# Clearing of the adjacency staging slots on ScalarE in the narrow path, with one more range test behind the wide flag

A Trainium2 kernel in raw Bass, reviewed for correctness before it was run.

## The reference

~~~python
import numpy as np
import jax
import jax.numpy as jnp
def _softmax(x, axis=-1):
    return jax.nn.softmax(x, axis=axis)
def _gelu(x):
    return jax.nn.gelu(x, approximate=True)
def _silu(x):
    return jax.nn.silu(x)
def _sigmoid(x):
    return jax.nn.sigmoid(x)
def _layernorm(x, axis=-1, eps=1e-05):
    m = jnp.mean(x, axis=axis, keepdims=True)
    v = jnp.var(x, axis=axis, keepdims=True)
    return (x - m) / jnp.sqrt(v + eps)
def _scatter_add(tgt, idx, src, axis=0):
    return tgt.at[idx].add(src)
def _segment_sum(src, seg, n):
    return jax.ops.segment_sum(src, seg, n)
kernel_name = 'mk_gnn_resnorm_d2_gnn_r32_e9491b'
def setup_inputs(seed: int=0):
    np.random.seed(seed)
    _w = jnp.asarray
    def _rec_inputs():
        import jax
        import jax.numpy as jnp
        _gk = jax.random.key(seed)
        x = -0.000202 + 1 * jax.random.normal(jax.random.fold_in(_gk, 1), (3125, 128), jnp.float32)
        _s = jax.random.randint(jax.random.fold_in(_gk, 2), (25000,), 0, 3125, jnp.int32)
        _d = jax.random.randint(jax.random.fold_in(_gk, 3), (25000,), 0, 3125, jnp.int32)
        _loop = jnp.arange(3125, dtype=jnp.int32)
        src = jnp.concatenate([_s, _d, _loop])
        dst = jnp.concatenate([_d, _s, _loop])
        _o = jnp.argsort(dst, stable=True)
        src = src[_o]
        dst = dst[_o]
        edge_attr_128 = -8.513e-05 + 0.999844 * jax.random.normal(jax.random.fold_in(_gk, 12), (53125, 128), jnp.float32)
        edge_type_32 = jax.random.randint(jax.random.fold_in(_gk, 13), (53125,), 0, 32, jnp.int32)
        edge_weight1 = jax.random.uniform(jax.random.fold_in(_gk, 14), (53125, 1), jnp.float32, 0.0, 0.999998)
        return (x, src, dst, edge_attr_128, edge_type_32, edge_weight1)
    x, src, dst, edge_attr_128, edge_type_32, edge_weight1 = _rec_inputs()
    def _L0_gnn_setup():
        import jax, jax.numpy as jnp
        import numpy as np
        N_NODES = 50000
        N_EDGES = 15625
        IN_FEAT = 128
        OUT_FEAT = 128
        NUM_RELS = 32
        NUM_BASES = 8
        key = jax.random.key(seed)
        ks = jax.random.split(key, 8)
        h = jax.random.normal(ks[0], (N_NODES, IN_FEAT), dtype=jnp.float32)
        src = jax.random.randint(ks[1], (N_EDGES,), 0, N_NODES, dtype=jnp.int32)
        dst = jax.random.randint(ks[2], (N_EDGES,), 0, N_NODES, dtype=jnp.int32)
        etype = jax.random.randint(ks[3], (N_EDGES,), 0, NUM_RELS, dtype=jnp.int32)
        norm = jax.random.uniform(ks[4], (N_EDGES, 1), dtype=jnp.float32)
        weight = jax.random.normal(ks[5], (NUM_BASES, IN_FEAT, OUT_FEAT), dtype=jnp.float32) * 0.05
        w_comp = jax.random.normal(ks[6], (NUM_RELS, NUM_BASES), dtype=jnp.float32) * 0.3
        bias_param = jax.random.normal(ks[7], (OUT_FEAT,), dtype=jnp.float32) * 0.05
        return {'h': h, 'src': src, 'dst': dst, 'etype': etype, 'norm': norm, 'weight': weight, 'w_comp': w_comp, 'bias_param': bias_param}
    _L0_gnn_all = _L0_gnn_setup()
    _L0_gnn_in = {k: v for k, v in _L0_gnn_all.items() if k in ('weight', 'w_comp', 'bias_param')}
    del _L0_gnn_all
    def _L1_gnn_setup():
        import jax, jax.numpy as jnp
        import numpy as np
        N_NODES = 50000
        N_EDGES = 20000
        EMB = 128
        BN_EPS = 1e-05
        key = jax.random.key(seed)
        ks = jax.random.split(key, 8)
        node_feat = jax.random.normal(ks[0], (N_NODES, EMB), dtype=jnp.float32)
        edge_feat = jax.random.normal(ks[1], (N_EDGES, EMB), dtype=jnp.float32)
        src = jax.random.randint(ks[2], (N_EDGES,), 0, N_NODES, dtype=jnp.int64)
        dst = jax.random.randint(ks[3], (N_EDGES,), 0, N_NODES, dtype=jnp.int64)
        eps = jnp.zeros((1,), dtype=jnp.float32)
        W1 = jax.random.normal(ks[4], (EMB, 2 * EMB), dtype=jnp.float32) * (1.0 / np.sqrt(EMB))
        b1 = jnp.zeros((2 * EMB,), dtype=jnp.float32)
        gamma = jnp.ones((2 * EMB,), dtype=jnp.float32)
        beta = jnp.zeros((2 * EMB,), dtype=jnp.float32)
        W2 = jax.random.normal(ks[5], (2 * EMB, EMB), dtype=jnp.float32) * (1.0 / np.sqrt(2 * EMB))
        b2 = jnp.zeros((EMB,), dtype=jnp.float32)
        return {'node_feat': node_feat, 'edge_feat': edge_feat, 'src': src, 'dst': dst, 'eps': eps, 'W1': W1, 'b1': b1, 'gamma': gamma, 'beta': beta, 'W2': W2, 'b2': b2}
    _L1_gnn_all = _L1_gnn_setup()
    _L1_gnn_in = {k: v for k, v in _L1_gnn_all.items() if k in ('eps', 'W1', 'b1', 'gamma', 'beta', 'W2', 'b2')}
    del _L1_gnn_all
    return {'x': x, 'src': src, 'dst': dst, 'edge_attr_128': edge_attr_128, 'edge_type_32': edge_type_32, 'edge_weight1': edge_weight1, 'L0_gnn_weight': _L0_gnn_in['weight'], 'L0_gnn_w_comp': _L0_gnn_in['w_comp'], 'L0_gnn_bias_param': _L0_gnn_in['bias_param'], 'L1_gnn_eps': _L1_gnn_in['eps'], 'L1_gnn_W1': _L1_gnn_in['W1'], 'L1_gnn_b1': _L1_gnn_in['b1'], 'L1_gnn_gamma': _L1_gnn_in['gamma'], 'L1_gnn_beta': _L1_gnn_in['beta'], 'L1_gnn_W2': _L1_gnn_in['W2'], 'L1_gnn_b2': _L1_gnn_in['b2']}
def reference(x, src, dst, edge_attr_128, edge_type_32, edge_weight1, L0_gnn_weight, L0_gnn_w_comp, L0_gnn_bias_param, L1_gnn_eps, L1_gnn_W1, L1_gnn_b1, L1_gnn_gamma, L1_gnn_beta, L1_gnn_W2, L1_gnn_b2):
    import jax
    import jax.numpy as jnp
    def _L0_gnn_ref(h, src, dst, etype, norm, weight, w_comp, bias_param):
        import jax, jax.numpy as jnp
        import numpy as np
        N_NODES = 50000
        N_EDGES = 15625
        IN_FEAT = 128
        OUT_FEAT = 128
        NUM_RELS = 32
        NUM_BASES = 8
        hsrc = h[src]
        coef = w_comp[etype]
        msg = jnp.zeros((hsrc.shape[0], weight.shape[2]), dtype=h.dtype)
        for b in range(weight.shape[0]):
            msg = msg + hsrc @ weight[b] * coef[:, b][:, None]
        msg = msg * norm
        node_repr = jax.ops.segment_sum(msg, dst, num_segments=h.shape[0])
        node_repr = node_repr + bias_param
        return jax.nn.relu(node_repr)
    def _L1_gnn_ref(node_feat, edge_feat, src, dst, eps, W1, b1, gamma, beta, W2, b2):
        import jax, jax.numpy as jnp
        import numpy as np
        N_NODES = 50000
        N_EDGES = 20000
        EMB = 128
        BN_EPS = 1e-05
        msg = node_feat[src] + edge_feat
        neigh = jax.ops.segment_sum(msg, dst, num_segments=node_feat.shape[0])
        rst = (1.0 + eps[0]) * node_feat + neigh
        h = rst @ W1 + b1
        mean = jnp.mean(h, axis=0)
        var = jnp.var(h, axis=0)
        h = (h - mean) * jax.lax.rsqrt(var + BN_EPS) * gamma + beta
        h = jax.nn.relu(h)
        out = h @ W2 + b2
        return out
    x = _layernorm(x + _L0_gnn_ref(x, src, dst, edge_type_32, edge_weight1, L0_gnn_weight, L0_gnn_w_comp, L0_gnn_bias_param), axis=-1)
    x = _layernorm(x + _L1_gnn_ref(x, edge_attr_128, src, dst, L1_gnn_eps, L1_gnn_W1, L1_gnn_b1, L1_gnn_gamma, L1_gnn_beta, L1_gnn_W2, L1_gnn_b2), axis=-1)
    return x
_drawn_inputs = setup_inputs
def setup_inputs(seed=0):
    import zlib
    import numpy as np
    out = dict(_drawn_inputs(seed))
    spreads = {'L1_gnn_b1': (0.0, 0.1),
     'L1_gnn_gamma': (1.0, 0.2),
     'L1_gnn_beta': (0.0, 0.1),
     'L1_gnn_b2': (0.0, 0.1)}
    factors = {}
    for name, (base, spread) in spreads.items():
        noise = np.random.default_rng([zlib.crc32(name.encode()), seed]).standard_normal(out[name].shape)
        drawn = base * np.exp(spread * noise) if base else spread * noise
        out[name] = jnp.asarray(drawn.astype(out[name].dtype))
    for name, factor in factors.items():
        out[name] = (out[name] * factor).astype(out[name].dtype)
    return out
~~~

## The kernel before

This version passed the check below.

Parts that the change does not touch are left out, as marked.

~~~python
from contextlib import ExitStack
import concourse.bass as bass
from concourse import mybir
F32 = mybir.dt.float32
F16 = mybir.dt.float16
BF16 = mybir.dt.bfloat16
I32 = mybir.dt.int32
ALU = mybir.AluOpType
ACT = mybir.ActivationFunctionType
AX_X = mybir.AxisListType.X
AX_XY = mybir.AxisListType.XY
ENGINE = mybir.EngineType
P = 128
WIN = 20
FRONT = 12
SHIFT = 5
BACK = WIN - SHIFT
GROUP = 8
UNIT = 2
RING = 4
PAIR = 2
KEYRING = 6
SLOTS = 4
SPREAD = 144
SPAN = 132
BLOCK = 2
CHUNK = 512
LN_EPS = 1e-5
BN_EPS = 1e-5
def gnn_resnorm_kernel(nc, x, src, dst, edge_attr, etype, norm, weight, w_comp, bias0,
                       eps, w1, b1, gamma, beta, w2, b2, out):
    N, F = x.shape
    E = src.shape[0]
    B = weight.shape[0]
    R = w_comp.shape[0]
    H = w1.shape[1]
    assert F == P and H == 2 * P and R == 32
    T = -(-E // P)
    U = T // UNIT
    GU = GROUP // UNIT
    COUPLES = U // 2
    FRESH = E - (T - 1) * P
    TQ = T // 4
    assert T == 4 * TQ and T % (GROUP * RING) == 0 and 0 < FRESH <= P
    GROUPS = T // GROUP
    NP = N + WIN - 1
    WIDE = 125
    WIDES = -(-N // WIDE)
    assert WIDES * WIDE <= NP and 4 * WIDE <= 512
    CHUNKS = N // CHUNK
    REST = N - CHUNKS * CHUNK
    CT = CHUNK // P
    assert CHUNKS % 2 == 0 and 0 < REST <= P
    QUADS = TQ // 4
    STEPS = QUADS // 2
    EVEN = N // 16 * 16
    MOST = TQ // 16 * 16
    assert TQ == 8 * STEPS and 0 < MOST < TQ - 1 and EVEN < N and 32 * B <= 512
    HIGHS = -(-N // P)
    KEYS = HIGHS * WIN
    FAR = 4096.0
    PAIRS = GROUPS // PAIR
    BLOCKS = PAIRS // BLOCK
    PITCH = HIGHS * BACK + 1
    assert SHIFT <= FRONT <= BACK and PITCH % 2 == 0
    assert PAIR * GROUP * P <= 2048 and KEYS <= 512 and FAR > KEYS and BLOCKS % 2 == 1
    PU = PAIR * GU
    RU = RING * GU
# ... lines 69 to 71 left out
    LOOPED = CHUNKS - 1
    SIDES = 6
# ... lines 74 to 80 left out
    FIRST = [-(-(done_unit(k) + 4) // 2) * 2 for k in range(LOOPED)]
    BACK_AT, ROOT_AT, TURN_AT, KEEP_AT = 6, 11, 15, 16
    STRIDE = done_unit(1) - done_unit(0)
    assert FIRST[-1] + 20 < U and all(done_unit(k) == done_unit(0) + k * STRIDE for k in range(LOOPED))
    NEARS, FARS, COEFS = 2, 2, 5
    RUN_TILES = CT * SPREAD
    FREE_COEF = -(-RUN_TILES // (GROUP * B))
    LEAD = 3
# ... lines 89 to 114 left out
                    used[place] = w
                    break
        return runs, reached
    RUNS, REACHED = plan_runs()
    NRUNS = len(RUNS)
    RUN_AT = {run[0]: n for n, run in enumerate(RUNS)}
    LAST_RUNS = [(b, REACHED[b] * CT) for b in range(BLOCKS)]
    FILLS = [(b, first, LOOPED * CT) for b, first in LAST_RUNS if first < LOOPED * CT]
    LOAD_ORDER = [b for b, _, _ in FILLS] + [b for b in range(BLOCKS) if REACHED[b] == LOOPED]
    FINALS = FILLS + [(b, LOOPED * CT, HIGHS) for b in range(BLOCKS)]
    FINAL_BANKS = (7, 3, 4, 6, 5, 1)
    LATE_CHUNKS = ((CHUNKS - 1, CHUNK), (CHUNKS, REST))
    ALL_CHUNKS = tuple((k, CHUNK) for k in range(CHUNKS)) + ((CHUNKS, REST),)
    OUT_BANKS = (4, 5, 6, 7, 2, 3, 0)
    SHARED = (2, 4)
    def run_bank(n):
        return 6 + (RUNS[n][0] + 1) % 2
    def runs_before(w):
        return sum(run[0] < w for run in RUNS)
    def run_uses(n):
        return [m for m in range(n) if RUNS[m][4] == RUNS[n][4]]
    assert HIGHS * SPREAD % GROUP == 0
    adjacency = nc.dram_tensor("adjacency", (P, PAIRS, HIGHS * SPREAD), F16, kind="Internal").ap()
    x1_table = nc.dram_tensor("x1_table", (N, F), F32, kind="Internal").ap()
    with ExitStack() as ctx:
        def sb(name, shape, dt=F32):
            return ctx.enter_context(nc.sbuf_tensor(name, shape, dt))
        def sem(name):
            return ctx.enter_context(nc.semaphore(name))
        attrs = sb("attrs", [P, 2 * GROUP, F])
        weighted_flat = sb("weighted", [P, 2 * GROUP * B * WIN])
        WIDTHS, STARTS, KEY_WIDTHS = (WIN, BACK), (0, SHIFT), (FRONT, BACK)
        HALF = GROUP // 2
        def weighted_tiles(s, i):
            lo = s * HALF * B * sum(WIDTHS) + i * HALF * B * WIDTHS[0]
            return weighted_flat[:, lo:lo + HALF * B * WIDTHS[i]].rearrange("p (t b n) -> p t b n", b=B, n=WIDTHS[i])
        rows_a = attrs[0:TQ, :, :].rearrange("p (i q) f -> p i q f", q=4)
        rows_b = weighted_flat[0:TQ, :].rearrange("p (i q f) -> p i q f", q=4, f=F)
        src_rows, high_rows, dst_rows = rows_a[:, 0].bitcast(I32), rows_a[:, 1].bitcast(I32), rows_a[:, 2].bitcast(I32)
        srcf_rows, dstf_rows, rel_rows, norm_rows, key_rows = rows_a[:, 3], rows_b[:, 0], rows_b[:, 1], rows_b[:, 2], rows_b[:, 3]
        base_col = sb("base_col", [TQ, 2])
        start_col = sb("start_col", [TQ, 4])
        reach_col = sb("reach_col", [TQ, 2, 4])
        beyond = sb("beyond", [TQ, 8])
        ones_col = sb("ones_col", [TQ, 1])
        high_col = sb("high_col", [TQ, 2])
        src_i = sb("src_i", [P, T], I32)
        rel_t = sb("rel_t", [P, T])
        norm_t = sb("norm_t", [P, T])
        key_t = sb("key_t", [P, T])
        base_row = sb("base_row", [1, GROUPS, 2, GU], I32)
        extremes = sb("extremes", [1, 1])
        wide_flag = sb("wide_flag", [1, 1], I32)
        coef = sb("coef", [P, T, B])
        coef_flat = coef[:, :, :].rearrange("p t b -> p (t b)")
        adj_flat = sb("adj_flat", [P, 2 * HIGHS * SPREAD], F16)
        assert 2 * HIGHS * SPREAD >= 20 * P + 2 * T + 32 * TQ
        adj_ring = adj_flat[:, 0:2 * HIGHS * SPREAD].rearrange("p (s n) -> p s n", s=2)
        assert B * WIDE <= B * F
        dst_t = adj_flat[:, 20 * P:20 * P + 2 * T].bitcast(F32)
        quad_hot = adj_flat[:, 0:16 * P].bitcast(BF16).rearrange("p (s e) -> p s e", s=4)
        quad_rows = adj_flat[0:TQ, 20 * P + 2 * T:20 * P + 2 * T + 32 * TQ]
        etype16_rows = adj_flat[0:TQ, 16 * P:20 * P].rearrange("p (q e) -> p q e", q=4)
        etype_rows = coef_flat[0:TQ, 0:4 * P].bitcast(I32).rearrange("p (q e) -> p q e", q=4)
        unit_row = coef_flat[0:1, 8 * P:8 * P + U]
        ranges = (U - 1, U - 1, U, U, LOOPED, 8, PAIRS)
        excess = [coef_flat[0:1, 10 * P + sum(ranges[:i]):10 * P + sum(ranges[:i + 1])] for i in range(len(ranges))]
        excess_row = coef_flat[0:1, 10 * P:10 * P + sum(ranges)]
        assert U <= 2 * P and 10 * P + sum(ranges) <= T * B
        etype_hot_flat = sb("etype_hot", [P, 26 * P])
        assert 26 * P >= N and 52 * P >= KEYRING * UNIT * PITCH
        relation_col = sb("relation_col", [P, 1])
        comp_diag = sb("comp_diag", [P, 4, B])
        comp_left = sb("comp_left", [P, 4, B])
        comp_parts = sb("comp_parts", [P, 3, 4 * B], BF16)
        ident = sb("ident", [P, P])
        ident16 = sb("ident16", [P, P], F16)
        iota_key = sb("iota_key", [P, PITCH], F16)
        iota_win = sb("iota_win", [P, WIN])
        iota_wide = sb("iota_wide", [P, WIDE])
        wide_starts = sb("wide_starts", [P, WIDES])
        iota_col = sb("iota_col", [P, 1])
        own_col = sb("own_col", [P, 1])
        zero_col = sb("zero_col", [P, 1])
        ln_eps_col = sb("ln_eps_col", [P, 1])
        bias0_col = sb("bias0_col", [P, 1])
        b1_col = sb("b1_col", [P, 2])
# ... lines 202 to 205 left out
        one_eps = sb("one_eps", [P, 1])
        sums_flat = sb("sums_flat", [P, (B + 1) * NP + SPREAD])
        sums = sums_flat[:, 0:(B + 1) * NP].rearrange("p (b n) -> p b n", n=NP)
        key_hot = etype_hot_flat[:, 0:KEYRING * UNIT * PITCH // 2].bitcast(F16).rearrange("p (s t n) -> p s t n", t=UNIT, n=PITCH)
        x1_t = sums[:, B - 1, 0:N]
        gathered_flat = sb("gathered_flat", [P, RING * GROUP * (F + P // 2)])
        gathered = gathered_flat[:, 0:RING * GROUP * F].rearrange("p (t f) -> p t f", f=F)
        LOW_AT = KEYRING * UNIT * PITCH // 2
# ... lines 214 to 216 left out
        LOW = RING * GROUP * F
        W_AT = LOW + T
        SIDE_AT = W_AT + B * F
        OUT_AT = SIDE_AT + SIDES * HIGHS // 2 + 1
# ... lines 221 to 251 left out
        LAST_TILES = HIGHS - (LOOPED - 1) * CT
        RUN_WIDTH, LAST_WIDTH = 2 * CT * SPREAD // 2, LAST_TILES * SPREAD // 2
# ... lines 254 to 287 left out
        psum = ctx.enter_context(nc.psum_tensor("psum", [P, 8, 512], F32))
# ... lines 289 to 294 left out
        def adj_counts(u):
            return adj_psum(u).rearrange("p (h n) -> p h n", n=WIN)
        def pair_counts(p):
            return adj_ring[:, p % 2, :].rearrange("p (h n) -> p h n", n=SPREAD)
        const_ready = sem("const_ready")
# ... lines 300 to 435 left out
        def _(sp):
            for s in range(2):
                sp.sem_inc(x1_out[s], 16)
            def load_rows(rows, ap, signal, spare=None):
# ... lines 440 to 447 left out
                else:
                    sp.dma_start(rows[TQ - 1:TQ, 3, P - FRESH:P],
                                 ap[E - FRESH:E].rearrange("(t e) -> t e", t=1)).then_inc(signal, 16)
                    sp.dma_start(rows[TQ - 1:TQ, 3, 0:P - FRESH].unsqueeze(2), spare).then_inc(signal, 16)
            load_rows(src_rows, src, src_in)
            load_rows(dst_rows, dst, rows_in, dst[E - FRESH:E - FRESH + 1].partition_broadcast(P - FRESH).unsqueeze(0))
# ... lines 454 to 463 left out
            with sp.If(wide < 1):
                def load_attrs(g):
                    if g >= 2:
                        sp.wait_ge(sums_mm, (g - 1) * GU // 2)
                    lo = g % 2 * GROUP
                    own = GROUP - 1 if g + 1 == GROUPS else GROUP
                    sp.dma_start(attrs[:, lo:lo + own, :],
                                 attr_tiles[:, g * GROUP:g * GROUP + own, :]).then_inc(attrs_in[g % 2], 16)
                    if own < GROUP:
                        sp.dma_start(attrs[:, lo + own, :], edge_attr[last_edges, :]).then_inc(attrs_in[g % 2], 16)
                def store_adjacency(p):
                    sp.wait_ge(counts_added, (p + 1) * (PU - 1))
                    sp.dma_start(adjacency[:, p:p + 1, :].rearrange("p g n -> p (g n)"),
                                 adj_ring[:, p % 2, :]).then_inc(adj_out[p % 2], 16)
                def load_rows_of_x(k):
                    if k < LOOPED:
                        sp.wait_ge(bases_mm, k + 1)
                    else:
                        sp.wait_ge(sums_mm, COUPLES - GU // 2)
                    target = chunk_row(1, k)
                    if k < CHUNKS:
# ... lines 485 to 489 left out
                def stored(b):
                    for i in range(2):
                        sp.wait_ge(adj_out[i], 16 * (b + 1))
                def load_run(n):
                    w, b, first, last, place, step = RUNS[n]
# ... lines 495 to 506 left out
                def load_last(b):
                    place = LOAD_ORDER.index(b)
                    stored(b)
                    if place < 4:
                        sp.wait_ge(x1_back, LOOPED)
                        sp.wait_ge(parts_ready, LOOPED)
                    elif place < 6:
                        sp.wait_ge(select_ready, GROUPS)
# ... lines 515 to 519 left out
                    else:
                        sp.wait_ge(sums_mm, COUPLES)
                    sp.dma_start(last_buffer(b), counts_of(b, LAST_RUNS[b][1], HIGHS)).then_inc(last_in[place], 16)
                load_attrs(0)
                load_attrs(1)
# ... lines 525 to 571 left out
            def store_out(k, n):
                if k in SHARED:
                    sp.wait_ge(out_shared, CT * (SHARED.index(k) + 1))
                else:
                    sp.wait_ge(out_ready, sum(len(tiles_of(size)) for c, size in ALL_CHUNKS[:k + 1] if c not in SHARED))
                sp.dma_start(rows_of(out, k, n), out_stage[:, k * CT:(k + 1) * CT, :] if n == CHUNK
                             else out_stage[0:n, k * CT, :]).then_inc(out_done, 16)
# ... lines 579 to 582 left out
        def _(pool):
# ... lines 584 to 588 left out
            IMPRECISE = dict(allow_small_or_imprecise_dtypes=True)
            nc.gpsimd.iota(iota_win[:, :], [[1, WIN]], base=0, channel_multiplier=0, **IMPRECISE).then_inc(const_ready, 1)
            nc.gpsimd.iota(iota_wide[:, :], [[1, WIDE]], base=0, channel_multiplier=0, **IMPRECISE).then_inc(const_ready, 1)
            nc.gpsimd.iota(wide_starts[:, :], [[WIDE, WIDES]], base=0, channel_multiplier=0, **IMPRECISE).then_inc(const_ready, 1)
# ... lines 593 to 598 left out
            nc.gpsimd.iota(iota_key[:, :], [[1, PITCH]], base=0, channel_multiplier=0, **IMPRECISE).then_inc(const_ready, 1)
            nc.gpsimd.memset(zero_col[:, :], 0.0).then_inc(const_ready, 1)
            nc.gpsimd.memset(ln_eps_col[:, :], LN_EPS).then_inc(const_ready, 1)
            def gather_unit(u):
# ... lines 603 to 632 left out
        def _(act):
# ... lines 634 to 637 left out
            nc.scalar.activation(quad_rows.rearrange("p (t r) -> p t r", r=32),
                                 ident[0:TQ, 0:TQ].unsqueeze(2).to_broadcast([TQ, TQ, 32]), ACT.Copy).then_inc(quads_ready, 1)
            act.wait_ge(const_ready, 13)
            cut, total = 4 * NP, (B + 1) * NP + SPREAD
            nc.scalar.activation(sums_flat[:, 0:cut], zero_col[:, 0:1].to_broadcast([P, cut]),
                                 ACT.Copy).then_inc(zeroed, 1)
            act.dma_start(bias0_col[:, :], bias0.rearrange("(p a) -> p a", a=1)).then_inc(weights_in, 16)
            act.dma_start(b2_col[:, :], b2.rearrange("(p a) -> p a", a=1)).then_inc(weights_in, 16)
            for col, vec in ((b1_col, b1), (gamma_col, gamma), (beta_col, beta)):
                for j in range(2):
                    act.dma_start(col[:, j:j + 1],
                                  vec[j * P:(j + 1) * P].rearrange("(p a) -> p a", a=1)).then_inc(weights_in, 16)
            act.dma_start(eps_col[:, :], eps.partition_broadcast(P)).then_inc(weights_in, 16)
            act.dma_start(w_base, weight.rearrange("b i o -> i b o")).then_inc(weights_in, 16)
            act.dma_start(w1_sb, w1[:, :]).then_inc(weights_in, 16)
            act.dma_start(w2_sb, w2.rearrange("(j p) o -> p j o", p=P)).then_inc(weights_in, 16)
            act.wait_ge(low_ready, 1)
            act.wait_ge(turned, 1)
            nc.scalar.activation(key_t[:, :], psum[:, 3, 0:T], ACT.Copy).then_inc(cols_copied, 1)
            nc.scalar.activation(dst_t[:, :], psum[:, 2, 0:T], ACT.Copy).then_inc(cols_copied, 1)
            nc.scalar.activation(sums_flat[:, cut:total], zero_col[:, 0:1].to_broadcast([P, total - cut]),
                                 ACT.Copy).then_inc(zeroed, 1)
            wide = read_flag(act, ENGINE.Activation)
            def zero_adjacency(s, j):
                size = HIGHS * SPREAD // GROUP
                piece = nc.scalar.activation(adj_ring[:, s, j * size:(j + 1) * size],
                                             zero_col[:, 0:1].to_broadcast([P, size]), ACT.Copy)
                if j == GROUP - 1:
                    piece.then_inc(adj_zeroed, 1)
            def copy_counts(u):
                p, j = u // PU, u % PU
                if u % GU == 0:
                    offsets = nc.values_load_multi_w_load_instructions(
                        base_row[0:1, u // GU, 1, :], engines=(ENGINE.Activation,), min_val=0, max_val=SPREAD - WIN,
                        skip_runtime_bounds_check_because="the flag says so")[1]
                    places[:] = offsets
                counts, target = adj_counts(u), pair_counts(p)
                if j == 0:
                    act.wait_ge(adj_zeroed, p + 1)
                else:
                    act.wait_ge(counts_copied, u)
                    if u > SIDES:
                        act.wait_ge(counts_added, (u - SIDES) - (u - SIDES) // PU)
                act.wait_ge(counts_mm, u + 1)
                if j == 0:
                    nc.scalar.activation(target[:, :, 0:WIN], counts, ACT.Copy).then_inc(counts_copied, 1)
                else:
                    nc.scalar.activation(side[:, u % SIDES, :].unsqueeze(2), counts[:, :, 0:1],
                                         ACT.Copy).then_inc(side_ready, 1)
                    nc.scalar.activation(target[:, :, bass.ds(places[u % GU] + 1, WIN - 1)], counts[:, :, 1:WIN],
                                         ACT.Copy).then_inc(counts_copied, 1)
            def keep_agg(k, n):
                act.wait_ge(bases_mm, k + 1)
                nc.scalar.activation(chunk_row(0, k)[:, 0:n], psum[:, chunk_bank(k), 0:n], ACT.Relu,
                                     bias=bias0_col[:, 0:1]).then_inc(agg_kept, 1)
            def chunk_deviations(k, n):
                c, rows = len(tiles_of(n)), min(n, P)
                act.wait_ge(st_var, k * CT + c)
                nc.scalar.activation(ln_std[0:rows, k % 2, 0:c], ln_mv[0:rows, k % 2, 0:c, 1], ACT.Sqrt,
                                     bias=ln_eps_col[0:rows, 0:1]).then_inc(st_std, 1)
            def keep_x1_columns(k, n):
                act.wait_ge(x1_back, k + 1)
                nc.scalar.activation(x1_t[:, k * CHUNK:k * CHUNK + n], psum[:, chunk_bank(k), 0:n],
                                     ACT.Copy).then_inc(x1_kept, 1)
            places = [None] * GU
            with act.If(wide < 1):
                act.wait_ge(coef_ready, STEPS)
                act.wait_ge(cols_copied, 2)
                for j in range(GROUP):
                    zero_adjacency(0, j)
                for u in range(U):
                    for c in range(counted(u - 1), counted(u)):
                        p, j = c // PU, c % PU
                        copy_counts(c)
                        if p + 1 < PAIRS and j >= PU // 2:
                            if j == PU // 2 and p >= 1:
                                act.wait_ge(adj_out[(p + 1) % 2], 16 * ((p + 1) // 2))
                            for i in range(2):
                                zero_adjacency((p + 1) % 2, 2 * j - PU + i)
                    for k in range(LOOPED):
                        if u == FIRST[k] + 4:
                            keep_agg(k, CHUNK)
                        if u == FIRST[k] + ROOT_AT:
                            chunk_deviations(k, CHUNK)
                        if u == FIRST[k] + KEEP_AT:
                            keep_x1_columns(k, CHUNK)
                for k, n in LATE_CHUNKS:
                    keep_agg(k, n)
                for k, n in LATE_CHUNKS:
                    chunk_deviations(k, n)
                for k, n in LATE_CHUNKS:
                    keep_x1_columns(k, n)
            def wide_slots(r):
                for s in range(RU):
                    act.wait_ge(gather_in[s], 16 * UNIT)
                with act.Fori(0, T) as t:
                    act.wait_ge(wide_tile[r], t + 1)
                    nc.scalar.activation(src_slots[:, 0:1], src_i[:, bass.ds(t, 1)], ACT.Copy).then_inc(wide_slot[r], 1)
            def relu_agg(k, s, n):
                act.wait_ge(agg_mm, k + 1)
# ... lines 738 to 747 left out
            def keep_x1(k, s, n):
                act.wait_ge(x1_turned, k + 3)
                nc.scalar.activation(x1_t[:, span(k, n)], psum[:, 4 + s, 0:n], ACT.Copy).then_inc(x1_t_ready, 1)
            with act.If(wide > 0):
                wide_slots(0)
# ... lines 753 to 786 left out
        def _(pe):
# ... lines 788 to 843 left out
            def narrow_sums():
# ... lines 845 to 942 left out
                def final_products(n):
# ... lines 944 to 946 left out
                    tiles = tiles_in(last_buffer(b), LAST_RUNS[b][1], first, last)
                    pe.wait_ge(parts_ready, CHUNKS + 1 if last == HIGHS else LOOPED)
                    if n >= len(FINAL_BANKS):
                        pe.wait_ge(nbr_added, BLOCK * (NRUNS + n + 1 - len(FINAL_BANKS)))
                    elif bank < 6:
                        pe.wait_ge(counts_copied, U)
                    else:
                        pe.wait_ge(nbr_added, BLOCK * (1 + max(m for m in range(NRUNS) if run_bank(m) == bank)))
                        pe.wait_ge(x1_kept, LOOPED)
                    block_products(bank, tiles)
                pe.wait_ge(added, U)
# ... lines 958 to 1049 left out
        def _(dve):
# ... lines 1051 to 1070 left out
            nc.vector.scalar_tensor_tensor(low_t[:, :], key_t[:, :].bitcast(I32), -float(P), src_i[:, :], ALU.mult,
                                           ALU.add).then_inc(low_ready, 1)
            dve.wait_ge(rows_in, 16 * 5)
            link(nc.vector.tensor_copy(dstf_rows[:, :, :], dst_rows[:, :, :]))
# ... lines 1075 to 1109 left out
            def coefficients(c):
                dve.wait_ge(coef_mm, 2 * c + 2)
                nc.vector.tensor_tensor(
                    coef[:, c * 32:(c + 1) * 32, :],
                    psum[:, 7 - c % 2 * 7, 0:32 * B].rearrange("p (t b) -> p t b", b=B),
                    norm_t[:, c * 32:(c + 1) * 32].unsqueeze(2).to_broadcast([P, 32, B]),
                    ALU.mult).then_inc(coef_ready, 1)
            def places_hot(g, s):
                for i, n in enumerate(WIDTHS):
# ... lines 1119 to 1123 left out
            def weight_hot(g, s):
                dve.wait_ge(hot_ready, g + 1)
                for i, n in enumerate(WIDTHS):
                    last = nc.vector.tensor_tensor(
                        weighted_tiles(s % 2, i), hot_tiles(s % 2, i).unsqueeze(2).to_broadcast([P, HALF, B, n]),
                        coef[:, g * GROUP + i:(g + 1) * GROUP:UNIT, :].unsqueeze(3).to_broadcast([P, HALF, B, n]),
                        ALU.mult)
                last.then_inc(select_ready, 1)
            dve.wait_ge(const_ready, 10)
# ... lines 1133 to 1136 left out
            dve.wait_ge(norm_ready, 1)
            dve.wait_ge(cols_turned, 1)
            link(nc.vector.tensor_copy(unit_row, psum[0:1, 4, 0:U]))
            unit_bases = unit_row.rearrange("p (g j) -> p g j", j=GU)
            in_pairs = lambda ap: ap.rearrange("p (g h) j -> p g h j", h=PAIR)
            ahead, behind = base_row[:, :, 0, :], base_row[:, :, 1, :]
            in_groups = lambda ap: ap.rearrange("p (g j) -> p g j", j=GU)
            nc.vector.tensor_tensor(in_pairs(behind), in_pairs(unit_bases),
                                    in_pairs(unit_bases)[:, :, 0:1, 0:1].to_broadcast([1, PAIRS, PAIR, GU]),
                                    ALU.subtract)
            nc.vector.tensor_copy(ahead, unit_bases)
            nc.vector.scalar_tensor_tensor(excess[0], unit_row[:, 1:U], float(1 - WIN), unit_row[:, 0:U - 1],
                                           ALU.add, ALU.subtract)
            nc.vector.tensor_tensor(excess[1], psum[0:1, 4, U:2 * U - 1], unit_row[:, 1:U], ALU.subtract)
            link(nc.vector.scalar_tensor_tensor(
                excess[4], iota_win[0:1, 1:LOOPED + 1], float(CHUNK),
                unit_row[:, done_unit(0):done_unit(LOOPED - 1) + 1:STRIDE], ALU.mult, ALU.subtract))
            nc.vector.scalar_tensor_tensor(excess[6], psum[0:1, 4, U + PU - 1:2 * U:PU], float(1 - SPAN),
                                           unit_row[:, 0:U:PU], ALU.add, ALU.subtract)
            nc.vector.tensor_scalar(in_groups(excess[2]), behind, float(WIN - SPREAD), None, ALU.add)
            nc.vector.tensor_scalar(in_groups(excess[3]), behind, -1.0, None, ALU.mult)
            dve.wait_ge(turned, 1)
            link(nc.vector.tensor_copy(excess[5], psum[0:1, 4, 2 * U:2 * U + 8]))
            link(nc.vector.tensor_reduce(extremes[:, 0:1], excess_row, AX_X, ALU.max))
            nc.vector.tensor_scalar(wide_flag[:, :], extremes[:, 0:1], 0.0, None, ALU.is_gt).then_inc(flag_ready, 1)
            dve.wait_ge(low_ready, 1)
            nc.vector.tensor_copy(rel_t[:, :], psum[:, 1, 0:T]).then_inc(rel_copied, 1)
            def mask_last(*tables):
                dve.wait_ge(rel_copied, 1)
                dve.wait_ge(cols_copied, 2)
                nc.vector.tensor_scalar(own_col[:, :], iota_col[:, :], float(P - FRESH), None, ALU.is_ge).then_inc(masked, 1)
                dve.wait_ge(masked, 1)
                last_cols = [cols[:, T - 1:T] for cols in tables]
                for last_col in last_cols:
                    last = nc.vector.tensor_scalar(last_col, last_col, FAR, own_col[:, 0:1], ALU.add, ALU.mult)
                last.then_inc(masked, 1)
                dve.wait_ge(masked, 2)
                for last_col in last_cols:
                    last = nc.vector.tensor_scalar(last_col, last_col, -FAR, None, ALU.add)
                last.then_inc(masked, 1)
                dve.wait_ge(masked, 3)
            dve.wait_ge(const_ready, 13)
            for k in range(2, QUADS):
# ... lines 1180 to 1201 left out
            def chunk_residual(k, n):
# ... lines 1203 to 1209 left out
                nc.vector.tensor_tensor(node, psum[0:rows, chunk_bank(k), 0:c * P], chunk_row(1, k)[0:rows, 0:c * P],
                                        ALU.add).then_inc(res_done, 1)
                dve.wait_ge(res_done, k + 1)
                for i, top in tiles_of(n):
# ... lines 1214 to 1217 left out
            def chunk_norm(k, n):
# ... lines 1219 to 1223 left out
                for i, rows in tiles_of(n):
                    tile = node[0:rows, i * P:(i + 1) * P]
                    nc.vector.tensor_scalar(tile, tile, ln_mv[0:rows, k % 2, i, 0:1], ln_rstd[0:rows, k % 2, i:i + 1],
                                            ALU.subtract, ALU.mult).then_inc(st_norm, 1)
            def chunk_split(k, n, half):
                c, rows = len(tiles_of(n)), min(n, P)
                x1, rest = chunk_row(2, k)[0:rows, 0:c * P], chunk_row(3, k)[0:rows, 0:c * P]
                part = [x1_part(k, i)[0:rows, 0:c * P] for i in range(3)]
                if half == 0:
                    if k == CHUNKS:
                        dve.wait_ge(rest_zeroed, 1)
                    dve.wait_ge(st_norm, k * CT + c)
                    nc.vector.tensor_scalar(part[0], x1, 1.0, None, ALU.mult).then_inc(parts_step, 1)
                    dve.wait_ge(parts_step, k * 3 + 1)
                    nc.vector.tensor_tensor(rest, x1, part[0], ALU.subtract).then_inc(parts_step, 1)
                else:
                    dve.wait_ge(parts_step, k * 3 + 2)
                    nc.vector.tensor_scalar(part[1], rest, 1.0, None, ALU.mult).then_inc(parts_step, 1)
                    dve.wait_ge(parts_step, k * 3 + 3)
                    nc.vector.tensor_tensor(part[2], rest, part[1], ALU.subtract).then_inc(parts_ready, 1)
            def zero_rest_parts():
                nc.vector.memset(sums[:, 2, CHUNK // 2:CHUNK // 2 + 3 * F // 2], 0.0).then_inc(rest_zeroed, 1)
            def chunk_own(k, n):
                dve.wait_ge(x1_kept, k + 1)
                total = sums[:, B, k * CHUNK:k * CHUNK + n]
                nc.vector.scalar_tensor_tensor(total, x1_t[:, k * CHUNK:k * CHUNK + n], one_eps[:, 0:1], total,
                                               ALU.mult, ALU.add).then_inc(own_added, 1)
            def block_bases(b):
                return nc.values_load_multi_w_load_instructions(
# ... lines 1253 to 1255 left out
            def add_block(n, bank, firsts):
                dve.wait_ge(nbr_mm, n + 1)
                for j in range(BLOCK):
# ... lines 1259 to 1261 left out
                    nc.vector.tensor_tensor(window, psum[:, bank, j * SPAN:(j + 1) * SPAN], window,
                                            ALU.add).then_inc(nbr_added, 1)
            def narrow_sums():
                dve.wait_ge(cols_copied, 2)
                for u in range(KEYRING):
                    keys_hot(u)
                def shared_column(u, share):
                    p = u // PU
                    dve.wait_ge(counts_copied, u + 1)
                    dve.wait_ge(side_ready, u - u // PU)
                    if u % PU > 1:
                        dve.wait_ge(counts_added, u - 1 - u // PU)
                    shared = pair_counts(p)[:, :, bass.ds(share, 1)]
                    nc.vector.tensor_tensor(shared, side[:, u % SIDES, :].unsqueeze(2), shared, ALU.add).then_inc(counts_added, 1)
                def group_values(g, h, top):
                    return nc.values_load_multi_w_load_instructions(
# ... lines 1278 to 1280 left out
                for w in range(COUPLES):
# ... lines 1282 to 1297 left out
                    for j in range(2):
                        u = 2 * w + j
                        window = sums[:, :, bass.ds(places[u % GU], WIN)]
                        if u:
                            dve.wait_ge(added, u)
                        nc.vector.tensor_tensor(window, unit_psum(u), window, ALU.add).then_inc(added, 1)
                    for c in range(min(U, counted(2 * w - 2) + KEYRING), min(U, counted(2 * w) + KEYRING)):
                        keys_hot(c)
# ... lines 1306 to 1350 left out
            def bias_x1():
                nc.vector.tensor_scalar(x1_t[:, :], x1_t[:, :], b2_col[:, 0:1], None, ALU.add).then_inc(x1_biased, 1)
            def wide_round(r):
                adds = 2 if r == 0 else 1
                with dve.Fori(0, T) as t:
                    with dve.Fori(0, WIDES) as w:
                        j = t * WIDES + w
                        dve.wait_ge(wide_add[r], j * adds + 1)
                        nc.vector.tensor_scalar(wide_hot_sb[:, :], iota_wide[:, :], wide_starts[:, bass.ds(w, 1)],
                                                dst_t[:, bass.ds(t, 1)], ALU.add, ALU.is_equal).then_inc(wide_hot[r], 1)
                        if r == 0:
                            dve.wait_ge(wide_hot[r], j + 1)
                            nc.vector.tensor_tensor(
                                wide_weighted[:, :, :], wide_hot_sb[:, :].unsqueeze(1).to_broadcast([P, B, WIDE]),
                                coef[:, bass.ds(t, 1), :].rearrange("p t b -> p (t b)").unsqueeze(2)
                                .to_broadcast([P, B, WIDE]), ALU.mult).then_inc(wide_select, 1)
                        dve.wait_ge(wide_mm[r], j + 1)
                        if r == 0:
                            window = sums[:, 0:B, bass.ds(w * WIDE, WIDE)].rearrange("p (h b) n -> p h b n", b=4)
                            nc.vector.tensor_tensor(
                                window, psum[:, 0:B // 4, 0:4 * WIDE].rearrange("p h (b n) -> p h b n", b=4),
                                window, ALU.add).then_inc(wide_add[r], 1)
                        window = sums[:, B, bass.ds(w * WIDE, WIDE)]
                        nc.vector.tensor_tensor(window, wide_psum(B), window, ALU.add).then_inc(wide_add[r], 1)
                    dve.sem_inc(wide_tile[r], 1)
                dve.wait_ge(wide_add[r], T * WIDES * adds + 1)
# ... lines 1377 to 1383 left out
            def normalise(r, k, s, n, source, target, signal):
# ... lines 1385 to 1388 left out
                for i, rows in tiles_of(n):
                    nc.vector.tensor_scalar(target(i, rows), source(i, rows), ln_mv[0:rows, s, i, 0:1],
                                            ln_rstd[0:rows, s, i:i + 1], ALU.subtract, ALU.mult).then_inc(signal, 1)
            def first_residual(k, s, n):
                dve.wait_ge(x_in[s], (k - s) * 8 + 16)
# ... lines 1394 to 1397 left out
                nc.vector.tensor_tensor(node_stage[0:rows, s, 0:c, :],
                                        psum[0:rows, 2 + s, 0:c * P].rearrange("p (t f) -> p t f", f=F),
                                        x_stage[0:rows, s, 0:c, :], ALU.add).then_inc(res_ready[0], 1)
                dve.wait_ge(res_ready[0], k + 3)
                statistics(0, k, s, n, lambda i, rows: node_stage[0:rows, s, i, :])
# ... lines 1403 to 1405 left out
            def add_own(k, s, n):
                dve.wait_ge(x1_t_ready, k + 3)
                total = sums[:, B, span(k, n)]
                nc.vector.scalar_tensor_tensor(total, x1_t[:, span(k, n)], one_eps[:, 0:1], total,
                                               ALU.mult, ALU.add).then_inc(own_added, 1)
            dve.wait_ge(weights_in, 16 * 12)
            link(nc.vector.tensor_scalar(one_eps[:, :], eps_col[:, :], 1.0, None, ALU.add))
# ... lines 1413 to 1446 left out
            def second_norm(k, n):
# ... lines 1448 to 1453 left out
                if k in SHARED:
                    nc.vector.scalar_tensor_tensor(ln_shift[:, k % 2, :], ln_mv[:, k % 2, :, 0], -1.0, ln_rstd[:, k % 2, :],
                                                   ALU.mult, ALU.mult).then_inc(shift_ready, 1)
                    return
                for i, rows in tiles_of(n):
                    nc.vector.tensor_scalar(out_stage[0:rows, k * CT + i, :], out_tile(k, i, rows),
                                            ln_mv[0:rows, k % 2, i, 0:1], ln_rstd[0:rows, k % 2, i:i + 1],
                                            ALU.subtract, ALU.mult).then_inc(out_ready, 1)
            for k, n in ALL_CHUNKS:
                second_stats(k, n)
# ... lines 1464 to 1466 left out
_INS = ['x', 'src', 'dst', 'edge_attr_128', 'edge_type_32', 'edge_weight1', 'L0_gnn_weight', 'L0_gnn_w_comp',
        'L0_gnn_bias_param', 'L1_gnn_eps', 'L1_gnn_W1', 'L1_gnn_b1', 'L1_gnn_gamma', 'L1_gnn_beta', 'L1_gnn_W2',
        'L1_gnn_b2']
def kernel(**inputs):
# ... lines 1471 to 1476 left out
    for name in _INS:
# ... lines 1478 to 1481 left out
        args.append(nc.dram_tensor(f"in_{name}_dram", a.shape, _mybir.dt.from_np(a.dtype), kind="ExternalInput").ap())
    args.append(nc.dram_tensor("out_0_dram", inputs['x'].shape, _mybir.dt.float32, kind="ExternalOutput").ap())
# ... lines 1484 to 1487 left out
~~~

## The change

Each pair of groups builds its neighbour counts in one of two staging slots, and the eight unit windows of a pair already overwrite almost every column that is read later. The change stops clearing the whole slot and clears only columns `FILLED` to `SPAN` with one strided ScalarE copy per pair, issued after the last window of the previous pair. A new range, `excess[7]`, sends the kernel to the wide path if the last window of any pair ends before column `FILLED`. The aim is to take most of the clearing work off ScalarE.

~~~diff
--- before.py
+++ after.py
@@ -22,8 +22,9 @@
 KEYRING = 6
 SLOTS = 4
 SPREAD = 144
 SPAN = 132
+FILLED = 96
 BLOCK = 2
 CHUNK = 512
 LN_EPS = 1e-5
 BN_EPS = 1e-5
@@ -132,9 +133,9 @@
     def runs_before(w):
         return sum(run[0] < w for run in RUNS)
     def run_uses(n):
         return [m for m in range(n) if RUNS[m][4] == RUNS[n][4]]
-    assert HIGHS * SPREAD % GROUP == 0
+    assert FRONT + WIN <= FILLED < SPAN <= SPREAD
     adjacency = nc.dram_tensor("adjacency", (P, PAIRS, HIGHS * SPREAD), F16, kind="Internal").ap()
     x1_table = nc.dram_tensor("x1_table", (N, F), F32, kind="Internal").ap()
     with ExitStack() as ctx:
         def sb(name, shape, dt=F32):
@@ -176,9 +177,9 @@
         quad_rows = adj_flat[0:TQ, 20 * P + 2 * T:20 * P + 2 * T + 32 * TQ]
         etype16_rows = adj_flat[0:TQ, 16 * P:20 * P].rearrange("p (q e) -> p q e", q=4)
         etype_rows = coef_flat[0:TQ, 0:4 * P].bitcast(I32).rearrange("p (q e) -> p q e", q=4)
         unit_row = coef_flat[0:1, 8 * P:8 * P + U]
-        ranges = (U - 1, U - 1, U, U, LOOPED, 8, PAIRS)
+        ranges = (U - 1, U - 1, U, U, LOOPED, 8, PAIRS, PAIRS)
         excess = [coef_flat[0:1, 10 * P + sum(ranges[:i]):10 * P + sum(ranges[:i + 1])] for i in range(len(ranges))]
         excess_row = coef_flat[0:1, 10 * P:10 * P + sum(ranges)]
         assert U <= 2 * P and 10 * P + sum(ranges) <= T * B
         etype_hot_flat = sb("etype_hot", [P, 26 * P])
@@ -657,14 +658,14 @@
             nc.scalar.activation(dst_t[:, :], psum[:, 2, 0:T], ACT.Copy).then_inc(cols_copied, 1)
             nc.scalar.activation(sums_flat[:, cut:total], zero_col[:, 0:1].to_broadcast([P, total - cut]),
                                  ACT.Copy).then_inc(zeroed, 1)
             wide = read_flag(act, ENGINE.Activation)
-            def zero_adjacency(s, j):
-                size = HIGHS * SPREAD // GROUP
-                piece = nc.scalar.activation(adj_ring[:, s, j * size:(j + 1) * size],
-                                             zero_col[:, 0:1].to_broadcast([P, size]), ACT.Copy)
-                if j == GROUP - 1:
-                    piece.then_inc(adj_zeroed, 1)
+            def zero_tail(p):
+                if p >= 2:
+                    act.wait_ge(adj_out[p % 2], 16 * (p // 2))
+                nc.scalar.activation(pair_counts(p)[:, :, FILLED:SPAN],
+                                     zero_col[:, 0:1].unsqueeze(2).to_broadcast([P, HIGHS, SPAN - FILLED]),
+                                     ACT.Copy).then_inc(adj_zeroed, 1)
             def copy_counts(u):
                 p, j = u // PU, u % PU
                 if u % GU == 0:
                     offsets = nc.values_load_multi_w_load_instructions(
@@ -702,19 +703,14 @@
             places = [None] * GU
             with act.If(wide < 1):
                 act.wait_ge(coef_ready, STEPS)
                 act.wait_ge(cols_copied, 2)
-                for j in range(GROUP):
-                    zero_adjacency(0, j)
+                zero_tail(0)
                 for u in range(U):
                     for c in range(counted(u - 1), counted(u)):
-                        p, j = c // PU, c % PU
                         copy_counts(c)
-                        if p + 1 < PAIRS and j >= PU // 2:
-                            if j == PU // 2 and p >= 1:
-                                act.wait_ge(adj_out[(p + 1) % 2], 16 * ((p + 1) // 2))
-                            for i in range(2):
-                                zero_adjacency((p + 1) % 2, 2 * j - PU + i)
+                        if c % PU == PU - 1 and c // PU + 1 < PAIRS:
+                            zero_tail(c // PU + 1)
                     for k in range(LOOPED):
                         if u == FIRST[k] + 4:
                             keep_agg(k, CHUNK)
                         if u == FIRST[k] + ROOT_AT:
@@ -1154,8 +1150,10 @@
             nc.vector.scalar_tensor_tensor(excess[6], psum[0:1, 4, U + PU - 1:2 * U:PU], float(1 - SPAN),
                                            unit_row[:, 0:U:PU], ALU.add, ALU.subtract)
             nc.vector.tensor_scalar(in_groups(excess[2]), behind, float(WIN - SPREAD), None, ALU.add)
             nc.vector.tensor_scalar(in_groups(excess[3]), behind, -1.0, None, ALU.mult)
+            nc.vector.tensor_scalar(excess[7], in_pairs(behind)[:, :, PAIR - 1, GU - 1], -1.0, float(FILLED - WIN),
+                                    ALU.mult, ALU.add)
             dve.wait_ge(turned, 1)
             link(nc.vector.tensor_copy(excess[5], psum[0:1, 4, 2 * U:2 * U + 8]))
             link(nc.vector.tensor_reduce(extremes[:, 0:1], excess_row, AX_X, ALU.max))
             nc.vector.tensor_scalar(wide_flag[:, :], extremes[:, 0:1], 0.0, None, ALU.is_gt).then_inc(flag_ready, 1)
~~~

## The check

The check is the build for the chip, then a run in the instruction-level simulator with its race detector on. The run must end, and the outputs must be finite and agree with the reference within bounds. The ways it can end:

A. it passes
B. a data race: two accesses to the same memory (SBUF, PSUM or DRAM) that nothing orders, a PSUM bank conflict among them
C. a semaphore race: a wait that different increments can meet, or an increment or clear that is not ordered with a wait and can change what the wait sees
D. deadlock or hang: instructions wait on each other for ever, whether the build finds the cycle, the simulator stops, or the run times out
E. NaN or inf turns up in an output or on the way
F. wrong values: finite, but they differ from the reference by more than the check allows
G. a read of memory that was never written or still holds another tile's data, or an access out of bounds
H. the build refuses the kernel: no space, an operand or instruction that the hardware rules do not allow, or a check of the builder such as low-precision accumulation
I. the chip stops the program with an error

## The review, before the run

Sizes: T=416, U=208, PU=8, PAIRS=26, HIGHS=25, WIN=20. A slot is 25×144 fp16 and `adj_flat` holds two slots.

**Coverage of columns 0 to 131.** For j=0, `target[:, :, 0:WIN]` is written whole. Each later unit writes `places + 1` to `places + WIN - 1`. `excess[0]` bounds the step between unit bases by 19, so the windows leave no hole up to b_last+20. Sorted dst means that a later window overwrites only zeros of an earlier one. The column a unit shares with its predecessor is written before DVE adds `side` to it. `excess[7]` is 76 − b_last, so the narrow path has b_last+20 ≥ 96 and the cleared 96:132 closes the rest. Stale counts from pair p−2 cannot survive in 0:132.

**Does the flag fire?** Seven units are 1792 edges at mean degree 17, so b_last is about 105 with a deviation near 2.5. The last pair also spans 1792 edges between its first and last base. A value of 76 is far out of reach.

**`excess[7]`.** `in_pairs(behind)[:, :, PAIR - 1, GU - 1]` is [1, 26], and so is the output. It reads int32 `behind` after the same linked instruction that `excess[2]` and `excess[3]` rely on. The linked copy into `excess[5]` precedes the reduce. The ranges now total 895, and 1280+895=2175 fits in T·B=3328.

**`adj_zeroed`.** There is one increment per pair, 26 in all, against `adj_zeroed >= p + 1`. The old last piece also came after the copy of unit 8p+7, so the increment keeps its place in the stream. The wait at j=0 orders the clear before every window of that pair.

**Reuse of a slot.** `zero_tail(p)` waits for `16 * (p // 2)` on `adj_out[p % 2]`, which is exactly the store of pair p−2. That store waited for `counts_added`, which follows the DVE adds and the ScalarE copies. All window copies come after this wait in ScalarE order.

**Deadlock.** The wait on the store of pair p−1 used to come at j=4 of pair p. It now comes after j=7, which is weaker. Nothing visible besides ScalarE consumes `adj_zeroed`.

**Setup aliases.** `quad_hot`, `dst_t` and `quad_rows` lie in the slots. ScalarE still waits for `coef_ready` and `cols_copied` first, and it now writes a subset of what it wrote before.

**Operand shapes.** Output [P,25,36] has stride 144, and the input is `zero_col` broadcast over two dims. Other instructions already use such broadcasts. Fp16 in SBUF raises no alignment problem.

**Least trusted: columns 132:144 of each high block.** The old code cleared them and the new code does not. A window reaches them only when b_last > 112. `store_adjacency` still moves the whole `adj_ring[:, p % 2, :]`, so these bytes go to `adjacency` and can return with the run loads.

In slot 0 many hold finite setup leftovers. From `adj_flat` column 6720 up, no visible setup alias writes anything. `quad_rows` and `etype16_rows` cover only 104 partitions. NaN therefore travels through the DMA.

No visible engine instruction reads those bytes. The shared-column add reads column `share`, at most 124. `add_block` takes `psum[:, bank, j * SPAN:(j + 1) * SPAN]`, so the products must use only 132 columns per pair; `block_products` itself is not shown. NaN does not reach the result unless the simulator objects to a DMA carrying never-written bytes, or a hidden reader takes the full `SPREAD`.

**Numerics.** The counts and their products over 0:132 are unchanged.

The gap is a real read of unwritten bytes, but it looks inert. The other suspicions are closed by the lines quoted.

A 0.60, B 0.04, C 0.01, D 0.02, E 0.15, F 0.04, G 0.11, H 0.02, I 0.01

Forecast: A

## The result

The version read memory that it had not written, or went out of bounds.

~~~text
RuntimeError: Attempt to read data for sbuf tensor adj_flat (id: 22) accessed memory that's partially uninitialized
~~~

## The repair

A later version passed the same check. Against the failing version:

~~~diff
--- before.py
+++ after.py
@@ -656,20 +656,21 @@
             act.wait_ge(turned, 1)
             nc.scalar.activation(key_t[:, :], psum[:, 3, 0:T], ACT.Copy).then_inc(cols_copied, 1)
             nc.scalar.activation(dst_t[:, :], psum[:, 2, 0:T], ACT.Copy).then_inc(cols_copied, 1)
             nc.scalar.activation(sums_flat[:, cut:total], zero_col[:, 0:1].to_broadcast([P, total - cut]),
                                  ACT.Copy).then_inc(zeroed, 1)
             wide = read_flag(act, ENGINE.Activation)
             def zero_tail(p):
                 if p >= 2:
                     act.wait_ge(adj_out[p % 2], 16 * (p // 2))
-                nc.scalar.activation(pair_counts(p)[:, :, FILLED:SPAN],
-                                     zero_col[:, 0:1].unsqueeze(2).to_broadcast([P, HIGHS, SPAN - FILLED]),
+                end = SPREAD if p < 2 else SPAN
+                nc.scalar.activation(pair_counts(p)[:, :, FILLED:end],
+                                     zero_col[:, 0:1].unsqueeze(2).to_broadcast([P, HIGHS, end - FILLED]),
                                      ACT.Copy).then_inc(adj_zeroed, 1)
             def copy_counts(u):
                 p, j = u // PU, u % PU
                 if u % GU == 0:
                     offsets = nc.values_load_multi_w_load_instructions(
                         base_row[0:1, u // GU, 1, :], engines=(ENGINE.Activation,), min_val=0, max_val=SPREAD - WIN,
                         skip_runtime_bounds_check_because="the flag says so")[1]
                     places[:] = offsets
                 counts, target = adj_counts(u), pair_counts(p)
~~~

## Why

The old `zero_adjacency` cleared a whole slot for every pair, in pieces of `size = HIGHS * SPREAD // GROUP`. The new `zero_tail` writes only `pair_counts(p)[:, :, FILLED:SPAN]`, columns 96 to 131 of each 144-column block. The unit windows cover the columns below 96, and the clear and the windows together cover 96 to 131.

Columns 132 to 143 have no certain writer. A unit writes as far as `places + WIN - 1`, so it reaches column 132 only from a base of at least 113, and column 143 only from a base of 124. With about 17 edges per node, the last base of a pair is near 1792 / 17 = 105, and its window ends near column 124.

The reader was not narrowed to match. `store_adjacency` still sends the whole slot: `adj_ring[:, p % 2, :]`. Its wait on `counts_added` orders it after the count copies and the shared-column adds, but neither of those fills the twelve missing columns.

The setup tables that share `adj_flat` cover only part of the gap:

- `etype16_rows` (2048 to 2559) and `quad_rows` (3392 to 6719) lie on partitions 0 to 103 only. In slot 0, block 14 has its gap at columns 2148 to 2159, where partitions 104 to 127 have no visible writer.
- From column 6720 up, no visible line other than the slot's own writes touches the tensor. In slot 1, blocks 21 to 24 have their gaps there: 6756 to 6767 for block 21, up to 7188 to 7199 for block 24. No partition of these has a visible writer, short of a window from a base of 113 or more.

A store of such a slot reads mostly written bytes and some that never were. That is the message: `adj_flat` is "partially uninitialized".

The repair is `end = SPREAD if p < 2 else SPAN`, used in both the output slice and the broadcast shape. Pairs 0 and 1 are the first users of the two slots, so each slot has columns 132 to 143 cleared once, ahead of its windows and its first store. ScalarE program order, the `adj_zeroed` wait and the store's wait on `counts_added` give that order.

Later pairs may leave those columns alone, because the bytes stay written. They also stay zero: `excess[6]` sends the kernel to the wide path if a pair spans more than `SPAN` destination nodes, so a window that reaches past 131 carries only zero counts there.

The repair therefore cures the read of unwritten bytes. The padding in `adjacency` is defined zeros again.

Nothing else was changed between the two versions, and the second passed. This puts the fault in columns 132 to 143 of a slot's first use. `excess[7]`, the longer `ranges`, the new assert and the later placing of the clear have no part in it.

Storing only the first `SPAN` columns would also stop this read (not run). The run loads would then need the same narrowing, or they might read `adjacency` bytes never written.

The message names no instruction. Whether the store of pair 0 or of pair 1 stopped the run is not settled, since lines left out could write slot 0's gap. The full-slot store is the reader that the printed code shows.

## On a chip

Probably no harm: on a chip the store would carry whatever bytes SBUF held into padding of `adjacency`, and the visible `add_block` takes only `SPAN` columns per pair. This rests on the code. The body of `block_products` is not printed, and if it used the padding, chance bytes could enter the products.

## The review in hindsight

The review found the cause and chose another letter. It named columns 132:144 as the place of least trust, saw that `store_adjacency` "still moves the whole `adj_ring[:, p % 2, :]`", and found regions with no visible writer.

The step that went wrong is "NaN does not reach the result unless the simulator objects to a DMA carrying never-written bytes", followed by "it looks inert". It asked whether the values reach an output. The read itself is enough to fail, and the review put it aside unchecked as an exception.

Its own sentence "No visible engine instruction reads those bytes" is true, but it does not cover the reader that mattered, the DMA that the review had just named. Two lines show the mismatch: the clear ends at `SPAN`, and the store ends at `SPREAD`. Once a slot's first store was seen to read bytes without a visible writer, G should have stood above both A and E. Instead it got 0.11 against 0.15 for E.

The rest of the tracing, on `excess[7]`, the `adj_zeroed` counts and the reuse of slots, is not contradicted by the later pass.

## What to carry to other kernels

When a change narrows a clear, list every reader of the buffer, DMA stores included, and compare each reader's extent with the union of the writes that remain. Padding that no arithmetic uses still has to be written if a whole-slot copy moves it: here the simulator stopped at that read, with no need for a bad value in the output. Check the first use of each ring slot separately, as the repair does for `p < 2`, and check whether any later write can put something other than zero into padding that is cleared once.
